# A change to a kernel

A Trainium2 kernel in raw Bass. Each change is traced through the code before it is run; then its result is given, and at the end why.

## The inputs

The reference program's inputs, by name, type and shape:

~~~text
x: float32 [4, 512, 128]
ctx_1024: float32 [4, 154, 128]
g_xattn: float32 [2]
g_ffn: float32 [2]
L0_xattn_Wq: float32 [128, 128]
L0_xattn_bq: float32 [128]
L0_xattn_Wk: float32 [128, 128]
L0_xattn_bk: float32 [128]
L0_xattn_Wv: float32 [128, 128]
L0_xattn_bv: float32 [128]
L0_xattn_Wo: float32 [128, 128]
L0_xattn_bo: float32 [128]
L0_ffn_w_gate: float32 [384, 128]
L0_ffn_w_up: float32 [384, 128]
L0_ffn_w_down: float32 [128, 384]
L1_xattn_Wq: float32 [128, 128]
L1_xattn_bq: float32 [128]
L1_xattn_Wk: float32 [128, 128]
L1_xattn_bk: float32 [128]
L1_xattn_Wv: float32 [128, 128]
L1_xattn_bv: float32 [128]
L1_xattn_Wo: float32 [128, 128]
L1_xattn_bo: float32 [128]
L1_ffn_wf: float32 [128, 128]
L1_ffn_uf: float32 [128, 128]
L1_ffn_bf: float32 [128]
L1_ffn_wi: float32 [128, 128]
L1_ffn_ui: float32 [128, 128]
L1_ffn_bi: float32 [128]
L1_ffn_wc: float32 [128, 128]
L1_ffn_uc: float32 [128, 128]
L1_ffn_bc: float32 [128]
L1_ffn_wo: float32 [128, 128]
L1_ffn_uo: float32 [128, 128]
L1_ffn_bo: float32 [128]
L1_ffn_in_c: float32 [128]
~~~

## The kernel

This version passes the check below. Parts that the changes do not touch are left out, as marked.

~~~python
from contextlib import ExitStack
import numpy as np
import concourse.bass as bass
from concourse import mybir
F32 = mybir.dt.float32
F32R = mybir.dt.float32r
I16 = mybir.dt.int16
U16 = mybir.dt.uint16
ALU = mybir.AluOpType
ACT = mybir.ActivationFunctionType
AX = mybir.AxisListType
P = 128
B, T, C = 4, 512, 128
TT = T // P
S = 154
H, D = 16, 8
G, J = 4, 4
NF = 3
TAIL0 = S - 32
OWN = P - TAIL0
SCALE = float(D) ** -0.5
EPS = 1e-5
NEG = -2.0 ** 126
QMAX = 32767.0
WMAX = 7.0
SMIN = 1e-12
NBLK = 36
PARTS = 3
MAX0 = 96
SLOTS = 20
TILES = H + G
ROUNDS = 6
EARLY, LAST = 3, 13
FIRST_EARLY = 3
FIRST_EARLY_AT = 14
PRING = 8
SRING = 2
MRING = 3
FRING = SRING + MRING + 2
WQ, WV, WO = 0, 1, 2
WL1 = 3
WF, UF, WI, UI, WC, UC, WOUT, UOUT = range(6, 14)
NW = 14
BQ, BF, BI, BC, INC, BK = 0, 2, 3, 4, 5, 6
NCOL = BK + 2 * G
RV, RO, RFO, RG = 0, 2, 4, 5
def max_units(layer):
    units = [(h, J, P) for h in range(0, H, J)] if layer == 1 else []
    first = H if layer == 1 else 0
    return units + [(f, min(3, TT * H - f), S) for f in range(first, TT * H, 3)]
def parts(first, heads):
    cuts = [first] + [f for f in range(first + 1, first + heads) if f % J == 0] + [first + heads]
    return [(a // H, a % H // J, a % J, a - first, b - first) for a, b in zip(cuts, cuts[1:])]
UNITS = [max_units(0), max_units(1)]
# ... lines 55 to 67 left out
def units_before(n):
    return sum(len(UNITS[m // B]) for m in range(n))
PE_PLAN = [(1, "tail0", -1), (3, "tail1", -1), (4, "pre", 2), (8, "pre", 3), (6, "q", 2), (11, "q", 3), (7, "round0", 0), (8, "wo", -1),
# ... lines 71 to 75 left out
ACT_PLAN = [(5, "pre", 2), (6, "q", 2), (14, "top0", 1), (15, "top1", 1), (8, "pre", 3), (11, "q", 3), (16, "post", -1),
            (5, "step0", "first"), (7, "step1", "first"), (9, "step2", "first"),
            (17, "step0", "second"), (18, "step1", "second"), (19, "step2", "second")]
DVE_PLAN = [(0, "stat pre", 2), (3, "pre", 2), (3, "div0", -1), (3, "div1", -1), (5, "div2", -1), (6, "div3", -1),
            (7, "q", 2), (8, "wo", -1), (9, "stat post", -1), (13, "top", 1), (14, "post", -1), (16, "amax", -1),
            (10, "step", "first"), (19, "step", "second")]
STEPS = {(3, "first"): 0, (3, "second"): 1, (4, "first"): 2, (4, "second"): 3}
MISC_USERS = ("wo", "pre", "q", "post", "top")
WEIGHTS_AT = (0, B, 3)
SECOND_Q_AT = (-1, 3)
SECOND_QLOW_AT = (-1, 6)
VALUES_AT = ((0, -1, 5), (0, -1, 9))
FIRST_DIAGONAL_AT = (0, -1, 6)
MASKS_AT = (0, -1, 16)
KRING = 4
NEXT_KEYS_PE = {3: (0, 1, 2, 3, 4), 9: (5, 6, 7)}
NEXT_KEYS_ACT = {4: (0, 1, 2, 3), 7: (4, 5), 10: (6, 7)}
NEXT_KEYS_DVE = {7: (0, 1), 10: (2, 3, 4)}
QLOW_ON_DVE = {(m, b) for m in range(2) for b in range(2)}
QLOW_ON_POOL = [(m, b) for m in range(2) for b in range(B) if (m, b) not in QLOW_ON_DVE]
def ahead(layer):
    return 2
def in_turn(layer, shift, i):
    return i == -1 if shift == 3 else 0 <= i + shift < B and (shift < 2 or i > 0)
def planned(plan, layer, i, slot):
    for at, what, shift in plan:
        if at != slot:
            continue
        if what.startswith(("step", "state")):
            if layer == 1 and (i, shift) in STEPS:
                yield what, STEPS[i, shift]
        elif in_turn(layer, shift, i) and (layer == 0 or what != "amax"):
            yield what, min(i + shift, 2) if shift == 3 else i + shift
def norm_order():
    order = []
    for layer in range(2):
        for i in range(-2, B + 1):
            order += [(kind, layer, b) for kind, b in (("pre", i + 2), ("post", i - 1)) if 0 <= b < B]
    return order
NORMS = norm_order()
NORM_ON_DVE = {("pre", 0, 0), ("pre", 0, 1), ("post", 0, B - 1), ("pre", 1, 0)}
# ... lines 117 to 130 left out
def program(nc, x, w, wkr, ctxT, tailT, wffn, cols, rows, consts, masks, out):
    with ExitStack() as ctx:
        def sb(name, shape, dt=F32):
            return ctx.enter_context(nc.sbuf_tensor("sb_" + name, shape, dt))
        def bank(name):
            return ctx.enter_context(nc.psum_tensor("ps_" + name, [P, 512], F32))
        def sem(name):
            return ctx.enter_context(nc.semaphore(name))
        xr = sb("xr", [P, B * TT, C])
        wsb = sb("wsb", [P, NW, C])
        ctx_sb = sb("ctx", [P, B, S])
        tail_sb = sb("tail", [P, B, P])
        wf_sb = sb("wf", [P, NBLK, 32])
        wabs = sb("wabs", [P, 3, NBLK])
        wkr_sb = sb("wkr", [P, 2, G, P])
        wfT = sb("wfT", [P, 9, C])
        cols_sb = sb("cols", [P, NCOL])
        lcols = sb("lcols", [P, 2 * G])
        hcols = sb("hcols", [P, NCOL])
        rows_sb = sb("rows", [P, 6, C])
        tg = sb("tg", [P, 4])
        bog = sb("bog", [P, 2, C])
        bvt = sb("bvt", [P, 2, C])
        consts_sb = sb("consts", [P, P + 2 + J])
        ident = consts_sb[:, 0:P]
        own = consts_sb[:, P:P + 1]
        lowrow = consts_sb[:, P + 1:P + 2]
        block_of = [consts_sb[:, P + 2 + j:P + 3 + j] for j in range(J)]
        cmask = sb("cmask", [P, 2 * P + 32])
        identr = sb("identr", [P, P], F32R)
        maskr = sb("maskr", [P, 2 * P + 32], F32R)
        maskM, maskT, maskE = maskr[:, 0:P], maskr[:, P:2 * P], maskr[:, 2 * P:2 * P + 32]
        ones = sb("ones", [P, P])
        onesr = sb("onesr", [1, P], F32R)
        bfo = sb("bfo", [1, 2, C], F32R)
        stat6 = sb("stat6", [P, 4, TT, 6])
        mv = sb("mv", [P, 4, TT, 2])
        var = sb("var", [P, 4, TT])
        half = sb("half", [P, TT])
        rstd = sb("rstd", [P, 4, TT])
        nmean = sb("nmean", [P, 4, TT])
        xn = sb("xn", [P, 2, TT, C])
        pnT = sb("pnT", [P, B, T])
        K4 = sb("K4", [P, G, B, S], F32R)
        KT = sb("KT", [P, B, G, P], F32R)
        V4 = sb("V4", [P, B, G, J, 32])
        VT = sb("VT", [P, B, G, 64])
        kh = sb("kh", [P, KRING, 2 * S], F32R)
        tmp = sb("tmp", [P, 2, T])
        vf = tmp
        nm = sb("nm", [P, TT, H])
        nms = sb("nms", [P, TT, 2, J, G], F32R)
        orc = sb("orc", [P, 2, T // 32, 2])
        amax = sb("amax", [P, 5, 12])
        amx = sb("amx", [P, 5])
        sc = sb("sc", [P, 5, 4])
        fac = sb("fac", [P, 2, 2])
        cst = sb("cst", [P, T])
        with ExitStack() as stretch:
            def sb_here(name, shape, dt=F32):
                return stretch.enter_context(nc.sbuf_tensor("sb_" + name, shape, dt))
            q4 = {n: sb_here(f"Q4{n}", [P, G, T], F32R) for n in (1, 2)}
            qh = sb_here("qh", [P, 2, T], F32R)
            ql = sb_here("ql", [P, 2, T], F32R)
            kd = {2: sb_here("Kd2", [P, G, J, S], F32R)}
            xnT = sb_here("xnT", [P, T])
            sb_here("gap0", [P, 96])
            sb_here("gap2", [P, 2 * T])
            xg = sb_here("xg", [P, 2, TT, C])
            q4[0] = sb_here("Q40", [P, G, T], F32R)
            oq = sb_here("oq", [P, 2, T // 32, 2, 16])
            oc = sb_here("oc", [P, T // 32, 2, 2, D])
            oT = sb_here("oT", [P, T])
            pr = sb_here("pr", [P, PRING, T])
            kd[0] = sb_here("Kd0", [P, G, J, S], F32R)
            gt = sb_here("gt", [P, 3, T])
            qf = sb_here("qf", [P, T])
            sb_here("gap1", [P, 608])
            kd[1] = sb_here("Kd1", [P, G, J, S], F32R)
            nil = sb_here("nil", [32, 1, T])
            Q4, Kd = ([tiles[n] for n in range(3)] for tiles in (q4, kd))
            wn16 = gt[:, :, :].rearrange("p k t -> p (k t)").bitcast(I16)[:, 0:NBLK * 32].rearrange("p (n c) -> p n c", c=32)
            yt = pr[:, 0:B, :].rearrange("p b (t c) -> p b t c", c=C)
        with ExitStack() as stretch:
            def sb_here(name, shape, dt=F32):
                return stretch.enter_context(nc.sbuf_tensor("sb_" + name, shape, dt))
            front = sb_here("front", [P, B * T // 2 + B * T])
            n16 = front[:, 0:B * T // 2].bitcast(I16).rearrange("p (b t) -> p b t", b=B)
            xq = front[:, B * T // 2:].rearrange("p (b t) -> p b t", b=B)
            s16 = sb_here("s16", [P, B, NF, T], U16)
            u16 = sb_here("u16", [P, B, NF, T], I16)
            uf = sb_here("uf", [P, B, NF, T])
            gf = sb_here("gf", [P, B, NF, T])
            g16 = sb_here("g16", [P, B, NF, T], I16)
            uabs = front[:, :].bitcast(I16).rearrange("p (b m t) -> p b m t", b=B, m=NF)
            n2abs = s16[:, :, :, :].rearrange("p b m t -> p (b m t)").bitcast(I16).rearrange("p (b m t) -> p b m t", b=B, m=NF)
        score = [bank(f"score{n}") for n in range(SRING)]
        top = [bank(f"top{n}") for n in range(MRING)]
        pv = [bank(f"pv{n}") for n in range(2)]
        misc = bank("misc")
        fbank = score + top + pv
        ybank = score + pv
        kbank = score + top
        dbank = score + pv
        x_in = [sem(f"x_in{b}") for b in range(B)]
        w_in, small_in, k_in, tail_in, wl_in, wf_in, mask_in = (
            sem(n) for n in ("w_in", "small_in", "k_in", "tail_in", "wl_in", "wf_in", "mask_in"))
# ... lines 238 to 252 left out
        nmean_r, xn_r, xnT_r = sem("nmean_r"), sem("xn_r"), sem("xnT_r")
        qh_r, ql_r, qf_r = sem("qh_r"), sem("ql_r"), sem("qf_r")
# ... lines 255 to 263 left out
        am_r, fam_r, amx_r, sc_r = sem("am_r"), sem("fam_r"), sem("amx_r"), sem("sc_r")
        xq_r, g16_r, th_r, g2_r, n2_r, u16_r, o_r, n3_r, xo_r = (
            sem(n) for n in ("xq_r", "g16_r", "th_r", "g2_r", "n2_r", "u16_r", "o_r", "n3_r", "xo_r"))
        n16_r, smax_r = sem("n16_r"), sem("smax_r")
        s16_r, n2a_r = sem("s16_r"), sem("n2a_r")
        xod_r = sem("xod_r")
        uabs_r, n2abs_r = sem("uabs_r"), sem("n2abs_r")
        dmm, x2_r = sem("dmm"), sem("x2_r")
        gmm = sem("gmm")
        gt_r, ct_r, c_r = sem("gt_r"), sem("ct_r"), sem("c_r")
# ... lines 274 to 281 left out
            if kind == "q":
                if name[1:] in QLOW_ON_POOL:
                    return qf_r, QLOW_ON_POOL.index(name[1:]) + 1
                return ql_r, B * name[1] + name[2] + 1
            if kind == "top":
                return nmT_r, G * (B * name[1] + name[2] + 1)
            if kind == "wo":
                return res_r, B * name[1] + name[2] + 1
            if kind == "w":
                return wT_r, name[1] + 1
            return smax_r, name[1] + 1
        block = ctx.enter_context(nc.Block())
        def fill_misc(pe, name):
            if use[name] > 0:
                pe.wait_ge(*misc_read(misc_uses[use[name] - 1]))
        def weight(n):
            return wsb[:, n, :]
        def q_landed(n):
            return q_in[n % 3], 16 * 4 * (n // 3 + 1)
        @block.sync
        def _(sp):
            xd = x.rearrange("b (t p) c -> p b t c", p=P)
            sp.dma_start(xr[:, 0:TT, :], xd[:, 0]).then_inc(x_in[0], 16)
            sp.dma_start(ctx_sb[:, :, :], ctxT).then_inc(k_in, 16)
            sp.dma_start(wkr_sb[:, 0, :, :], wkr[:, 0]).then_inc(k_in, 16)
            sp.dma_start(wsb[:, 0:WL1, :], w[:, 0:WL1, :]).then_inc(w_in, 16)
            sp.dma_start(tail_sb[:, :, :], tailT).then_inc(tail_in, 16)
            for b in range(1, B):
                sp.dma_start(xr[:, TT * b:TT * b + TT, :], xd[:, b]).then_inc(x_in[b], 16)
            sp.dma_start(wf_sb[:, :, :], wffn).then_inc(wf_in, 16)
            sp.dma_start(wsb[:, WL1:NW, :], w[:, WL1:NW, :]).then_inc(wl_in, 16)
            sp.dma_start(wkr_sb[:, 1, :, :], wkr[:, 1]).then_inc(wl_in, 16)
            sp.dma_start(cmask[:, :], masks).then_inc(mask_in, 16)
            def queries(layer, b):
                n = B * layer + b
                if n >= 3:
                    sp.wait_ge(score_r, TILES * (n - 2))
                sp.wait_ge(nil_r, 1)
                if n == 4:
                    sp.wait_ge(o_r, B)
                if n == 5:
                    sp.wait_ge(xod_r, 1)
                    sp.wait_ge(xo_r, B - 1)
                if n == 6:
                    sp.wait_ge(n3_r, B)
                    sp.wait_ge(u16_r, B)
                sp.dma_start(Q4[n % 3][MAX0:P, :, :].bitcast(F32), nil[:, :, :].to_broadcast([32, G, T])).then_inc(q_in[n % 3], 16)
                for a, (src, ready) in enumerate(((qh, qh_r), (ql, ql_r), (qh, qh_r))):
                    sp.wait_ge(ready, n + 1)
                    sp.dma_start(Q4[n % 3][a:MAX0:PARTS, :, :].bitcast(F32),
                                 src[:, n % 2, :].bitcast(F32)).then_inc(q_in[n % 3], 16)
            for layer in range(2):
                for b in range(ahead(layer)):
                    queries(layer, b)
                for i in range(-1, B + 1):
                    if i == -1:
                        queries(layer, 2)
                    if 0 < i < B - 2:
                        queries(layer, i + 2)
            od = out.rearrange("b (t p) c -> p b t c", p=P)
            for b in range(B):
                sp.wait_ge(out_r, b + 1)
                sp.dma_start(od[:, b], xr[:, TT * b:TT * b + TT, :]).then_inc(out_in, 16)
            sp.wait_ge(out_in, 16 * B)
        @block.gpsimd
        def _(pool):
            chained = [0]
            chain = ctx.enter_context(nc.semaphore("pool_chain"))
            def link(ins):
                chained[0] += 1
                ins.then_inc(chain, 1)
                pool.wait_ge(chain, chained[0])
            nmeans = [0]
            pool.memset(half[:, :], -0.5).then_inc(half_r, 1)
            pool.memset(nil[:, :, :], 0.0).then_inc(nil_r, 1)
            def diagonal(layer, b):
                n = B * layer + b
                if n >= 3:
                    pool.wait_ge(score_r, TILES * (n - 2))
                if (layer, b) == (1, 2):
                    pool.wait_ge(dmm, B)
                pool.wait_ge(k4_r, 8 * layer + 8)
                pool.wait_ge(kd_r, n)
                for j in range(J):
# ... lines 366 to 383 left out
            def biases():
                pool.wait_ge(rows_in, 16)
                pool.wait_ge(gates, 1)
                for n in range(2):
                    pool.tensor_scalar(bvt[:, n, :], rows_sb[:, RV + n, :], own[:, 0:1], 1.0, ALU.mult, ALU.mult)\
                        .then_inc(bias_r, 1)
                for n in range(2):
                    pool.tensor_scalar(bog[:, n, :], rows_sb[:, RO + n, :], tg[:, n:n + 1], 1.0, ALU.mult, ALU.mult)\
                        .then_inc(bias_r, 1)
# ... lines 393 to 441 left out
            def q_low(layer, b):
                n = B * layer + b
                pool.wait_ge(qh_r, n + 1)
                pool.wait_ge(qf_r, QLOW_ON_POOL.index((layer, b)) + 1)
                if n >= 2:
                    pool.wait_ge(*q_landed(n - 2))
                pool.tensor_tensor(ql[:, n % 2, :], qf[:, :], qh[:, n % 2, :].bitcast(F32), ALU.subtract).then_inc(ql_r, 1)
            def root(k):
                pool.wait_ge(mv_r, k + 1)
                pool.tensor_scalar(var[:, k % 4, :], mv[:, k % 4, :, 1], EPS, 1.0, ALU.add, ALU.mult).then_inc(var_r, 1)
                pool.wait_ge(var_r, k + 1)
                pool.tensor_tensor(rstd[:, k % 4, :], var[:, k % 4, :], half[:, :], ALU.pow).then_inc(rstd_r, 1)
# ... lines 454 to 500 left out
        def _(act):
# ... lines 502 to 506 left out
            def copy_k(layer, c):
                k = 2 * G * layer + c
                bank_k = kbank[c % len(kbank)]
                act.wait_ge(kmm, k + 1)
                if k >= KRING:
                    act.wait_ge(k4_r, k - KRING + 1)
                col = k // 2
                act.activation(kh[:, k % KRING, :], bank_k[:, 0:2 * S], ACT.Identity, bias=lcols[:, col:col + 1],
                               scale=lowrow).then_inc(kh_r, 1)
            def copy_v(layer, kinds):
                if layer == 1:
                    act.wait_ge(v_r, 1)
                for t in kinds:
                    act.wait_ge(vmm, 2 * layer + t + 1)
                    act.activation(vf[:, t, :], pv[t][:, :], ACT.Copy).then_inc(vf_r, 1)
            def diagonal(layer, b):
                n = B * layer + b
                act.wait_ge(k4_r, 8 * layer + 8)
                act.wait_ge(kd_r, n)
                for j in range(J // 2 if n == 0 else J):
                    ins = act.activation(Kd[n % 3][:, :, j, :], K4[:, :, b, :].bitcast(F32), ACT.Copy, scale=block_of[j])
                ins.then_inc(kd_r, 1)
            def copy_normed(kind, layer, b):
                act.wait_ge(misc_full, use[kind, layer, b] + 1)
                if kind == "pre":
                    if (layer, b) != (0, 0):
                        act.wait_ge(qh_r, B * layer + b)
                    dst = xnT[:, :]
                else:
                    dst = pnT[:, b, :]
                    if layer == 1:
                        act.wait_ge(n16_r, B)
                act.activation(dst, misc[:, :], ACT.Copy).then_inc(xnT_r, 1)
            def copy_q(layer, b):
                n = B * layer + b
                act.wait_ge(misc_full, use["q", layer, b] + 1)
                if n >= 2:
                    act.wait_ge(*q_landed(n - 2))
                act.activation(qh[:, n % 2, :], misc[:, :], ACT.Identity,
                               bias=cols_sb[:, BQ + layer:BQ + layer + 1]).then_inc(qh_r, 1)
                if (layer, b) in QLOW_ON_POOL:
                    act.wait_ge(ql_r, n)
                    act.activation(qf[:, :], misc[:, :], ACT.Identity,
                                   bias=cols_sb[:, BQ + layer:BQ + layer + 1]).then_inc(qf_r, 1)
            def copy_top(layer, b, groups):
                n = B * layer + b
                act.wait_ge(misc_full, use["top", layer, b] + 1)
                if n >= 3:
                    act.wait_ge(score_r, TILES * (n - 2))
                for g in groups:
                    act.activation(Q4[n % 3][MAX0:P, g, :], misc[MAX0:P, :], ACT.Copy).then_inc(nmT_r, 1)
            def exps(layer, b, t):
                k = TILES * (B * layer + b) + t
                act.wait_ge(score_r, k + 1)
                if k >= PRING:
                    m, old = divmod(k - PRING, TILES)
                    act.wait_ge(pv_r, ROUNDS * m + (old // 4 + 1 if old < H else ROUNDS))
                q0 = P if layer == 1 and t >= H else 0
                act.activation(pr[:, k % PRING, q0:T], score[k % SRING][:, q0:T], ACT.Exp, scale=SCALE).then_inc(exp_r, 1)
            def gate_of(b, k):
                act.wait_ge(gmm, 3 * b + k + 1)
                if b > 0:
                    act.wait_ge(c_r, b + 2)
                bias = (hcols[:, BF:BF + 1], hcols[:, BI:BI + 1], cols_sb[:, BC:BC + 1])[k]
                act.activation(gt[:, k, :], top[k][:, :], ACT.Tanh, bias=bias, scale=(0.5, 0.5, 1.0)[k]).then_inc(gt_r, 1)
# ... lines 572 to 585 left out
            for layer in range(2):
# ... lines 587 to 615 left out
                if layer == 0:
                    def evacuate(t):
                        act.wait_ge(fmm, t + 1)
                        dst = gf if t < 12 else uf
                        act.activation(dst[:, t % 12 // 3, t % 3, :], fbank[t % FRING][:, :], ACT.Copy).then_inc(fev, 1)
                    def sigmoid16(c):
                        act.wait_ge(g16_r, c + 1)
                        act.wait_ge(sc_r, 2)
                        act.activation(gf[:, c, :, :], g16[:, c, :, :], ACT.Tanh, scale=sc[:, 1, 3:4]).then_inc(th_r, 1)
                        act.wait_ge(th_r, c + 1)
                        act.activation(s16[:, c, :, :], gf[:, c, :, :], ACT.Copy, bias=32768.0, scale=32768.0)\
                            .then_inc(s16_r, 1)
                    def up16(c):
                        act.wait_ge(sc_r, 3)
                        act.activation(u16[:, c, :, :], uf[:, c, :, :], ACT.Copy, scale=sc[:, 2, 2:3]).then_inc(u16_r, 1)
                    def up_size(c):
                        act.wait_ge(sc_r, 3)
                        act.activation(uabs[:, c, :, :], uf[:, c, :, :], ACT.Abs, scale=sc[:, 2, 2:3]).then_inc(uabs_r, 1)
                    def product_size(c):
                        act.wait_ge(sc_r, 4)
                        act.activation(n2abs[:, c, :, :], gf[:, c, :, :], ACT.Abs, scale=sc[:, 3, 3:4]).then_inc(n2abs_r, 1)
                    def product16(c):
                        act.wait_ge(sc_r, 4)
                        act.activation(g16[:, c, :, :], gf[:, c, :, :], ACT.Copy, scale=sc[:, 3, 3:4]).then_inc(n2a_r, 1)
                    def product(c):
                        act.wait_ge(n3_r, c + 1)
                        act.activation(gf[:, c, :, :], n2abs[:, c, :, :], ACT.Copy, scale=sc[:, 4, 1:2]).then_inc(xo_r, 1)
                    copy_v(1, (0, 1))
                    for c in range(1, B):
                        act.wait_ge(n16_r, c + 1)
                        act.activation(xq[:, c, :], n16[:, c, :], ACT.Copy, scale=sc[:, 0, 1:2]).then_inc(xq_r, 1)
                    for t in range(12):
                        evacuate(t)
                    evacuate(12)
                    sigmoid16(0)
                    evacuate(13)
                    sigmoid16(1)
                    for t in (14, 15):
                        evacuate(t)
                    sigmoid16(2)
                    for t in range(16, 24):
                        evacuate(t)
                    sigmoid16(3)
                    for c in range(B):
                        up_size(c)
                    for c in range(B):
                        product_size(c)
                    up16(0)
                    up16(1)
                    product16(2)
                    up16(2)
                    product16(3)
                    up16(3)
                    product(1)
                    product(2)
                    product(3)
                    copy_normed("pre", 1, 0)
                    copy_q(1, 0)
                    copy_normed("pre", 1, 1)
                    copy_q(1, 1)
                    diagonal(1, 1)
            for b in range(B):
                act.wait_ge(ymm, b + 1)
                act.activation(yt[:, b, :, :], ybank[b][:, :], ACT.Tanh).then_inc(y_r, 1)
        @block.tensor
        def _(pe):
            def keys(layer, c):
                ring = len(kbank)
                k = 2 * G * layer + c
                if layer == 1 and c == 0:
                    pe.wait_ge(wl_in, 32)
                    pe.wait_ge(top_red, units_before(B))
                    pe.wait_ge(exp_r, TILES * B)
                if c >= ring:
                    pe.wait_ge(k4_r, k - ring + 1)
                part = c % 2
                pe.matmul(kbank[c % ring][:, 0:2 * S], wkr_sb[:, layer, c // 2, :],
                          ctx_sb[:, 2 * part:2 * part + 2, :], start=True, stop=True).then_inc(kmm, 1)
            def values(layer, kinds):
                pe.wait_ge(tail_in, 16)
                pe.wait_ge(*((w_in, 16) if layer == 0 else (wl_in, 32)))
                if layer == 1:
                    pe.wait_ge(pvx, 2 * B)
                for t in kinds:
                    for b in range(B):
                        keys = (ctx_sb[:, b, 0:P], tail_sb[:, b, :])[t]
                        ins = pe.matmul(pv[t][:, P * b:P * b + P], keys, weight(WL1 * layer + WV), start=True, stop=True)
                    ins.then_inc(vmm, 1)
            def turn_normed(kind, layer, b):
                k = norm_no[kind, layer, b]
                pe.wait_ge(xn_r, k + 1)
                fill_misc(pe, (kind, layer, b))
                for t in range(TT):
                    ins = pe.transpose(misc[:, P * t:P * t + P], xn[:, kind == "post", t, :], ident[:, :])
                ins.then_inc(misc_full, 1)
            def project_q(layer, b):
                pe.wait_ge(xnT_r, norm_no["pre", layer, b] + 1)
                fill_misc(pe, ("q", layer, b))
                pe.matmul(misc[:, :], weight(WL1 * layer + WQ), xnT[:, :], start=True, stop=True).then_inc(misc_full, 1)
            def scores_for_top(layer, b, u):
                n = B * layer + b
# ... lines 717 to 737 left out
            def turn_top(layer, b):
                n = B * layer + b
                pe.wait_ge(nms_r, n + 1)
                fill_misc(pe, ("top", layer, b))
                for t in range(TT):
                    ins = pe.matmul(misc[MAX0:P, P * t:P * t + P], nms[:, t, :, :, :].rearrange("p a j g -> p (a j g)").bitcast(F32),
                                    ident[:, :], start=True, stop=True)
                ins.then_inc(misc_full, 1)
# ... lines 746 to 788 left out
            def project_out(layer, b):
                n = B * layer + b
                pe.wait_ge(oT_r, n + 1)
                fill_misc(pe, ("wo", layer, b))
                for t in range(TT):
                    ins = pe.matmul(misc[:, P * t:P * t + P], oT[:, P * t:P * t + P], weight(WL1 * layer + WO),
                                    start=True, stop=True)
                ins.then_inc(misc_full, 1)
            def state(b, k):
                if k == 0:
                    pe.wait_ge(c_r, b + 2)
                    pe.wait_ge(top_red, units_before(2 * B))
                if b > 0:
                    pe.wait_ge(gt_r, 3 * b - 2 + k)
                pe.matmul(top[k][:, :], weight((UF, UI, UC)[k]), cst[:, :], start=True, stop=False, skip_group_check=True)
            def step(b, k):
                if k == 0:
                    pe.wait_ge(xnT_r, norm_no["post", 1, b] + 1)
                pe.matmul(top[k][:, :], weight((WF, WI, WC)[k]), pnT[:, b, :], start=False, stop=True,
                          skip_group_check=True).then_inc(gmm, 1)
            def outputs_x(b):
                if b == 0:
                    pe.wait_ge(bfo_r, 3)
                    pe.wait_ge(exp_r, 2 * TILES * B)
                if b == 2:
                    pe.wait_ge(pvx, 2 * 2 * B)
                for a in range(2):
                    pe.matmul(ybank[b][:, :], onesr[:, :], bfo[:, a:a + 1, :].to_broadcast([1, TT, C]),
                              start=(a == 0), stop=False, skip_group_check=True)
                for t in range(TT):
                    pe.matmul(ybank[b][:, P * t:P * t + P], pnT[:, b, P * t:P * t + P], weight(WOUT),
                              start=False, stop=False, skip_group_check=True)
            def turn_weights():
                pe.wait_ge(wq_r, 1)
                for k in range(3):
                    fill_misc(pe, ("w", k))
                    for m in range(4 * k, min(4 * k + 4, 9)):
                        blk = wf_sb[:, 4 * m:4 * m + 4, :].rearrange("p a c -> p (a c)")
                        ins = pe.transpose(misc[:, P * (m % 4):P * (m % 4) + P], blk, ident[:, :])
                    ins.then_inc(misc_full, 1)
            def global_top(k):
                pe.wait_ge(amx_r, k + 1)
                fill_misc(pe, ("gb", k))
                pe.matmul(misc[:, 0:P], amx[:, k:k + 1].to_broadcast([P, P]), ident[:, :], start=True, stop=True)\
                    .then_inc(misc_full, 1)
            def keep_warm(n):
                for _ in range(n):
                    pe.matmul(top[0][:, 0:256], wfT[:, 0, :], wfT[:, 0:2, :], start=True, stop=True,
                              skip_group_check=True)
            def down(c):
                pe.wait_ge(*((xo_r, c) if c > 0 else (xod_r, 1)))
                for t in range(TT):
                    for m in range(NF):
                        ins = pe.matmul(dbank[c][:, P * t:P * t + P], gf[:, c, m, P * t:P * t + P],
                                        wfT[:, 6 + m, :], start=(t == 0 and m == 0), stop=(m == NF - 1),
                                        skip_group_check=True)
                ins.then_inc(dmm, 1)
            pe.wait_ge(k_in, 32)
            keys(0, 0)
            keys(0, 1)
            pe.wait_ge(small_in, 32)
            turn_normed("pre", 0, 0)
            for c in (2, 3, 4):
                keys(0, c)
            pe.wait_ge(w_in, 16)
            project_q(0, 0)
            for c in (5, 6, 7):
                keys(0, c)
            turn_normed("pre", 0, 1)
            for layer in range(2):
                for i in range(-1, B + 1):
                    for slot in range(SLOTS):
                        if 0 <= i < B and slot < TILES:
                            scores(layer, i, slot)
                        for b, u in units_at(layer, i, slot):
                            scores_for_top(layer, b, u)
                        for what, b in planned(PE_PLAN, layer, i, slot):
                            if what in ("pre", "post"):
                                turn_normed(what, layer, b)
                            elif what == "q":
                                project_q(layer, b)
                            elif what == "top":
                                turn_top(layer, b)
                            elif what == "wo":
                                project_out(layer, b)
                            elif what.startswith("round"):
                                weigh(layer, b, int(what[5]))
                            elif what.startswith("tail"):
                                weigh(layer, b, 4 + int(what[4]))
                            elif what.startswith("state"):
                                state(b, int(what[5]))
                            else:
                                step(b, int(what[4]))
                        if (i, slot) == SECOND_Q_AT:
                            project_q(layer, 1)
                        if (layer, i, slot) in VALUES_AT:
                            values(0, (VALUES_AT.index((layer, i, slot)),))
                        if (layer, i) == (1, B) and slot in (3, 4, 9):
                            outputs_x((3, 4, 9).index(slot))
                        if (layer, i) == (0, B):
                            for c in NEXT_KEYS_PE.get(slot, ()):
                                keys(1, c)
                            if slot == 9:
                                values(1, (0, 1))
                        if (layer, i, slot) == WEIGHTS_AT:
                            turn_weights()
                if layer == 0:
                    pe.wait_ge(ones_r, 1)
                    pe.wait_ge(wT_r, 3)
                    pe.wait_ge(pvx, 2 * B)
                    pe.wait_ge(exp_r, TILES * B)
                    global_top(0)
                    pe.wait_ge(k4_r, 4 * G)
                    pe.wait_ge(vf_r, 4)
                    for t in range(24):
                        c, m = t % 12 // 3, t % 3
                        if t < 12 and m == 0:
                            pe.wait_ge(xq_r, c + 1)
                        if t >= FRING:
                            pe.wait_ge(fev, t - FRING + 1)
                        pe.matmul(fbank[t % FRING][:, :], wfT[:, 3 * (t // 12) + m, :], xq[:, c, :],
                                  start=True, stop=True).then_inc(fmm, 1)
                        if t == 12:
                            global_top(1)
                    for k in range(2, 4):
                        global_top(k)
                    pe.wait_ge(fev, 24)
                    pe.wait_ge(o_r, 2)
                    keep_warm(6)
                    global_top(4)
                    keep_warm(2)
                    pe.wait_ge(sc_r, 5)
                    keep_warm(4)
                    for c in range(3):
                        down(c)
                    turn_normed("pre", 1, 0)
                    project_q(1, 0)
                    down(3)
                    turn_normed("pre", 1, 1)
                    pe.wait_ge(const_r, 2)
                    pe.wait_ge(x2_r, 2)
            outputs_x(B - 1)
            pe.wait_ge(c_r, B + 2)
            for b in range(B):
                for t in range(TT):
                    ins = pe.matmul(ybank[b][:, P * t:P * t + P], cst[:, P * t:P * t + P], weight(UOUT),
                                    start=False, stop=True, skip_group_check=True)
                ins.then_inc(ymm, 1)
        @block.vector
        def _(dve):
            chained = [0]
            chain = ctx.enter_context(nc.semaphore("chain"))
            def link(ins):
                chained[0] += 1
                ins.then_inc(chain, 1)
                dve.wait_ge(chain, chained[0])
            def keys(layer, c):
                k = 2 * G * layer + c
                g, part = divmod(c, 2)
                dve.wait_ge(kh_r, k + 1)
                if k == 2 * G:
                    dve.wait_ge(kd_r, B)
                    dve.wait_ge(kt_r, 1)
                dst = K4[:, g, 2 * part:2 * part + 2, :].rearrange("p b s -> p (b s)")
                dve.scalar_tensor_tensor(out=dst, in0=kbank[c % len(kbank)][:, 0:2 * S],
                                         scalar=cols_sb[:, BK + k // 2:BK + k // 2 + 1],
                                         in1=kh[:, k % KRING, :].bitcast(F32), op0=ALU.add,
                                         op1=ALU.subtract).then_inc(k4_r, 1)
            def weights():
                dve.wait_ge(wf_in, 16)
                link(dve.tensor_reduce(wabs[:, 0, :], wf_sb[:, :, :], AX.X, ALU.max, apply_absolute_value=True))
                link(dve.tensor_scalar(wabs[:, 1, :], wabs[:, 0, :], 1.0 / WMAX, SMIN, ALU.mult, ALU.max))
                link(dve.reciprocal(wabs[:, 2, :], wabs[:, 1, :]))
                wide = [P, NBLK, 32]
                link(dve.tensor_tensor(wn16[:, :, :], wf_sb[:, :, :],
                                       wabs[:, 2, :].unsqueeze(2).to_broadcast(wide), ALU.mult))
                link(dve.tensor_scalar(wn16[:, :, :], wn16[:, :, :], WMAX, -WMAX - 1.0, ALU.min, ALU.max))
                dve.tensor_tensor(wf_sb[:, :, :], wn16[:, :, :],
                                  wabs[:, 1, :].unsqueeze(2).to_broadcast(wide), ALU.mult).then_inc(wq_r, 1)
            def norm_stats(kind, layer, b):
                k = norm_no[kind, layer, b]
                if (kind, layer) == ("pre", 0):
                    dve.wait_ge(x_in[b], 16)
                elif kind == "pre":
                    dve.wait_ge(x2_r, b + 1)
                else:
                    dve.wait_ge(res_r, B * layer + b + 1)
                for t in range(TT):
                    ins = dve.bn_stats(stat6[:, k % 4, t, :], xr[:, TT * b + t, :])
                link(ins)
                for t in range(TT):
                    ins = dve.bn_aggr(mv[:, k % 4, t, :], stat6[:, k % 4, t, :])
                ins.then_inc(mv_r, 1)
            def norm(kind, layer, b):
                if (kind, layer, b) not in NORM_ON_DVE:
                    return
                k = norm_no[kind, layer, b]
                dve.wait_ge(mv_r, k + 1)
                dve.wait_ge(rstd_r, k + 1)
                if B * layer + b > 0:
                    dve.wait_ge(xnT_r, norm_no[kind, (B * layer + b - 1) // B, (b - 1) % B] + 1)
                for t in range(TT):
                    ins = dve.tensor_scalar(xn[:, kind == "post", t, :], xr[:, TT * b + t, :], mv[:, k % 4, t, 0:1],
                                            rstd[:, k % 4, t:t + 1], ALU.subtract, ALU.mult)
                ins.then_inc(xn_r, 1)
            def normed_max(b):
                dve.wait_ge(xn_r, norm_no["post", 0, b] + 1)
                dve.tensor_reduce(amax[:, 0, b:b + 1], xn[:, 1, :, :], AX.XY, ALU.max,
                                  apply_absolute_value=True).then_inc(am_r, 1)
            def q_low(layer, b):
                n = B * layer + b
                if (layer, b) not in QLOW_ON_DVE:
                    return
                dve.wait_ge(qh_r, n + 1)
                if n >= 2:
                    dve.wait_ge(*q_landed(n - 2))
                dve.scalar_tensor_tensor(out=ql[:, n % 2, :], in0=misc[:, :],
                                         scalar=cols_sb[:, BQ + layer:BQ + layer + 1],
                                         in1=qh[:, n % 2, :].bitcast(F32), op0=ALU.add,
                                         op1=ALU.subtract).then_inc(ql_r, 1)
            def take_top(layer, b, u):
                k = units_before(B * layer + b) + u
                f0, heads, keys = UNITS[layer][u]
                if u == 0 and k > 0:
                    dve.wait_ge(nms_r, B * layer + b)
                dve.wait_ge(top_r, k + 1)
                dve.tensor_reduce(nm[:, :, :].rearrange("p t h -> p (t h)")[:, f0:f0 + heads],
                                  top[k % MRING][:, 0:keys * heads].rearrange("p (h k) -> p h k", h=heads),
                                  AX.X, ALU.max, negate=True).then_inc(top_red, 1)
            def split_top(layer, b):
                n = B * layer + b
                dve.wait_ge(top_red, units_before(n + 1))
                src = nm[:, :, :].rearrange("p t (g j) -> p t j g", g=G)
                part = [nms[:, :, a, :, :] for a in range(2)]
                if n > 0:
                    dve.wait_ge(nmT_r, G * n)
                dve.tensor_copy(part[0], src).then_inc(nmh_r, 1)
                dve.wait_ge(nmh_r, n + 1)
                dve.tensor_tensor(part[1], src, part[0].bitcast(F32), ALU.subtract).then_inc(nms_r, 1)
# ... lines 1028 to 1045 left out
            def residual(layer, b):
                n = B * layer + b
                dve.wait_ge(misc_full, use["wo", layer, b] + 1)
                dve.wait_ge(xg_r, n + 1)
                dve.scalar_tensor_tensor(out=xr[:, TT * b:TT * b + TT, :].rearrange("p t c -> p (t c)"),
                                         in0=misc[:, :], scalar=tg[:, layer:layer + 1],
                                         in1=xg[:, n % 2, :, :].rearrange("p t c -> p (t c)"),
                                         op0=ALU.mult, op1=ALU.add).then_inc(res_r, 1)
# ... lines 1054 to 1065 left out
            def part_max(k, n_parts):
                dve.wait_ge(*((am_r, B), (fam_r, 12), (fam_r, 24), (am_r, 2 * B), (o_r, B))[k])
                dve.tensor_reduce(amx[:, k:k + 1], amax[:, k, 0:n_parts], AX.X, ALU.max).then_inc(amx_r, 1)
            def whole_top(k):
                dve.wait_ge(misc_full, use["gb", k] + 1)
                dve.tensor_reduce(sc[:, k, 0:1], misc[:, 0:P], AX.X, ALU.max).then_inc(smax_r, 1)
                dve.wait_ge(smax_r, k + 1)
            def factor(k, raw, a, b=None):
                first = fac[:, k, 0:1]
                if b is None:
                    link(dve.tensor_scalar(first, a, raw, None, ALU.mult))
                else:
                    link(dve.tensor_scalar(first, a, b, None, ALU.mult))
                link(dve.tensor_scalar(fac[:, k, 1:2], first, 1.0 / QMAX, None, ALU.mult))
            def scale_of(k):
                f = fac[:, max(k - 3, 0), :]
                link(dve.tensor_scalar(sc[:, k, 1:2], sc[:, k, 0:1], f[:, 1:2] if k >= 3 else 1.0 / QMAX, SMIN,
                                       ALU.mult, ALU.max))
                ins = dve.reciprocal(sc[:, k, 2:3], sc[:, k, 1:2])
                if k >= 3:
                    link(ins)
                    ins = dve.tensor_scalar(sc[:, k, 3:4], sc[:, k, 2:3], f[:, 0:1], None, ALU.mult)
                elif k == 1:
                    link(ins)
                    ins = dve.tensor_scalar(sc[:, k, 3:4], sc[:, k, 1:2], 0.5, None, ALU.mult)
                ins.then_inc(sc_r, 1)
                dve.wait_ge(sc_r, k + 1)
            def ffn():
                flat = lambda t, c: t[:, c, :, :].rearrange("p m t -> p (m t)")
                def whole_max(k, c, src):
                    dve.tensor_reduce(amax[:, k, c:c + 1], flat(src, c), AX.X, ALU.max,
                                      apply_absolute_value=True).then_inc(am_r, 1)
                def absmax(t):
                    dve.wait_ge(fev, t + 1)
                    src = gf if t < 12 else uf
                    dve.tensor_reduce(amax[:, 1 + t // 12, t % 12:t % 12 + 1], src[:, t % 12 // 3, t % 3, :], AX.X, ALU.max,
                                      apply_absolute_value=True).then_inc(fam_r, 1)
                def gate16(c):
                    dve.wait_ge(fev, 3 * c + 3)
                    dve.tensor_scalar(flat(g16, c), flat(gf, c), sc[:, 1, 2:3], None, ALU.mult).then_inc(g16_r, 1)
                def gated(c):
                    dve.wait_ge(s16_r, c + 1)
                    dve.wait_ge(g16_r, c + 1)
                    dve.tensor_tensor(flat(gf, c), flat(g16, c), flat(s16, c), ALU.mult).then_inc(g2_r, 1)
                def gated_max(c):
                    dve.wait_ge(g2_r, c + 1)
                    whole_max(3, c, gf)
                def product16(c):
                    dve.tensor_scalar(flat(g16, c), flat(gf, c), sc[:, 3, 3:4], None, ALU.mult).then_inc(n2_r, 1)
                def outer(c):
                    dve.wait_ge(uabs_r, c + 1)
                    dve.wait_ge(n2abs_r, c + 1)
                    dve.tensor_tensor_reduce(out=flat(uabs, c), in0=flat(n2abs, c), in1=flat(uabs, c), scale=1.0, scalar=0.0,
                                             op0=ALU.mult, op1=ALU.max, accum_out=amax[:, 4, c:c + 1]).then_inc(o_r, 1)
                def last16(c):
                    dve.wait_ge(*((n2_r, c + 1) if c < 2 else (n2a_r, c - 1)))
                    dve.wait_ge(u16_r, c + 1)
                    dve.scalar_tensor_tensor(out=flat(n2abs, c), in0=flat(g16, c), scalar=sc[:, 4, 3:4], in1=flat(u16, c),
                                             op0=ALU.mult, op1=ALU.mult).then_inc(n3_r, 1)
                def ffn_residual(c):
                    dve.wait_ge(dmm, c + 1)
                    xc = xr[:, TT * c:TT * c + TT, :].rearrange("p t c -> p (t c)")
                    dve.scalar_tensor_tensor(out=xc, in0=dbank[c][:, :], scalar=tg[:, 2:3], in1=xc,
                                             op0=ALU.mult, op1=ALU.add).then_inc(x2_r, 1)
                part_max(0, B)
                for c in (5, 6, 7):
                    keys(1, c)
                whole_top(0)
                scale_of(0)
                for c in range(B):
                    dve.wait_ge(xnT_r, norm_no["post", 0, B - 1] + 1)
                    dve.tensor_scalar(n16[:, c, :], pnT[:, c, :], sc[:, 0, 2:3], None, ALU.mult).then_inc(n16_r, 1)
                    if c == 0:
                        dve.wait_ge(n16_r, c + 1)
                        dve.tensor_scalar(xq[:, c, :], n16[:, c, :], sc[:, 0, 1:2], None, ALU.mult).then_inc(xq_r, 1)
                for t in range(12):
                    absmax(t)
                part_max(1, 12)
                whole_top(1)
                scale_of(1)
                gate16(0)
                absmax(12)
                gate16(1)
                gate16(2)
                absmax(13)
                factor(0, 2.0 ** -16, sc[:, 1, 1:2])
                gated(0)
                gated_max(0)
                gate16(3)
                gated(1)
                gated_max(1)
                for t in range(14, 24):
                    absmax(t)
                part_max(2, 12)
                gated(2)
                whole_top(2)
                scale_of(2)
                gated_max(2)
                gated(3)
                gated_max(3)
                part_max(3, B)
                whole_top(3)
                scale_of(3)
                product16(0)
                factor(1, 1.0, sc[:, 3, 1:2], sc[:, 2, 1:2])
                for c in range(B):
                    outer(c)
                part_max(4, B)
                product16(1)
                whole_top(4)
                scale_of(4)
                last16(0)
                dve.wait_ge(n3_r, 1)
                dve.tensor_scalar(flat(gf, 0), flat(n2abs, 0), sc[:, 4, 1:2], None, ALU.mult).then_inc(xod_r, 1)
                last16(1)
                last16(2)
                ffn_residual(0)
                norm_stats("pre", 1, 0)
                last16(3)
                norm("pre", 1, 0)
                ffn_residual(1)
                norm_stats("pre", 1, 1)
                ffn_residual(2)
                q_low(1, 0)
                norm("pre", 1, 1)
                ffn_residual(3)
            dve.memset(ones[:, :], 1.0).then_inc(ones_r, 1)
            dve.wait_ge(ones_r, 1)
            norm_stats("pre", 0, 0)
            dve.wait_ge(small_in, 32)
            dve.tensor_scalar(lcols[:, :], cols_sb[:, BK:BK + 2 * G], lowrow, None, ALU.mult).then_inc(lcol_r, 1)
            norm("pre", 0, 0)
            keys(0, 0)
            keys(0, 1)
            norm_stats("pre", 0, 1)
            keys(0, 2)
            keys(0, 3)
            norm("pre", 0, 1)
            keys(0, 4)
            q_low(0, 0)
            for c in (5, 6, 7):
                keys(0, c)
            dve.wait_ge(k4_r, 8)
            for j in (2, 3):
                ins = dve.tensor_scalar(Kd[0][:, :, j, :], K4[:, :, 0, :].bitcast(F32), block_of[j], None, ALU.mult)
            ins.then_inc(kd0_r, 1)
            for layer in range(2):
                for i in range(-1, B + 1):
                    for slot in range(SLOTS):
                        if (i, slot) == (-1, 0):
                            norm_stats("pre", layer, 2)
                        for b, u in units_at(layer, i, slot):
                            take_top(layer, b, u)
                        for what, b in planned(DVE_PLAN, layer, i, slot):
                            if what.startswith("stat"):
                                norm_stats(what[5:], layer, b)
                            elif what.startswith("div"):
                                divide(layer, b, int(what[3]))
                            elif what == "wo":
                                residual(layer, b)
                            elif what in ("pre", "post"):
                                norm(what, layer, b)
                            elif what == "amax":
                                normed_max(b)
# ... lines 1230 to 1242 left out
                    if layer == 0 and i == B - 1:
# ... lines 1244 to 1253 left out
                        for wu in (UF, UI, UC, UOUT):
                            ins = dve.tensor_scalar(wsb[:, wu, :], wsb[:, wu, :], 0.5, None, ALU.mult)
                        ins.then_inc(c_r, 1)
                if layer == 0:
# ... lines 1258 to 1264 left out
_WEIGHTS = ["L0_xattn_Wq", "L0_xattn_Wv", "L0_xattn_Wo", "L1_xattn_Wq", "L1_xattn_Wv", "L1_xattn_Wo",
            "L1_ffn_wf", "L1_ffn_uf", "L1_ffn_wi", "L1_ffn_ui", "L1_ffn_wc", "L1_ffn_uc", "L1_ffn_wo",
            "L1_ffn_uo"]
def constants():
    a = np.arange(P)
    ident = np.eye(P)
    top = np.where(a[None, :] > a[:, None], NEG, 0.0)
    main = np.where(a[:, None] > a[None, :], NEG, 0.0)
    tail = np.where((a % 32)[:, None] > np.arange(32)[None, :] + OWN, NEG, 0.0)
    own = (a % 32 >= OWN)[:, None]
    low = ((a < MAX0) & (a % PARTS == 2))[:, None]
    head = np.where(a < MAX0, a // PARTS // D, a % H // G)[:, None] == np.arange(J)[None, :]
    return tuple(np.concatenate(parts, axis=1).astype(np.float32) for parts in ((ident, own, low, head), (top, main, tail)))
def kernel(**inputs):
# ... lines 1279 to 1296 left out
    tail = np.zeros((C, B, 4, 32), np.float32)
    tail[:, :, :, OWN:] = ctx[:, :, None, P:]
    wffn = [np.asarray(inputs[f"L0_ffn_w_{n}"]).reshape(NF, P, C).transpose(1, 0, 2).reshape(P, -1) for n in ("gate", "up")]
    wffn.append(np.asarray(inputs["L0_ffn_w_down"]))
# ... lines 1301 to 1319 left out
    args = [nc.dram_tensor(k, v.shape, F32, kind="ExternalInput").ap() for k, v in arrays.items()]
    out = nc.dram_tensor("out", (B, T, C), F32, kind="ExternalOutput").ap()
# ... lines 1322 to 1325 left out
~~~

## The check

Each version is built for the chip and then run in the instruction-level simulator with its race detector on. The run must end, and the outputs must be finite and agree with the reference within bounds. A version can fail by a data race, a semaphore race, a deadlock, NaN or inf, wrong values, a read of memory that it has not written, or a refusal by the build. The simulator fills memory that was never written with NaN and refuses most reads of bytes that still belong to an earlier tile.

## Change 1, to the kernel above

~~~diff
--- before.py
+++ after.py
@@ -320,8 +320,8 @@
                 if n == 4:
                     sp.wait_ge(o_r, B)
                 if n == 5:
-                    sp.wait_ge(xod_r, 1)
-                    sp.wait_ge(xo_r, B - 1)
+                    sp.wait_ge(xod_r, 2)
+                    sp.wait_ge(xo_r, 2)
                 if n == 6:
                     sp.wait_ge(n3_r, B)
                     sp.wait_ge(u16_r, B)
@@ -668,7 +668,6 @@
                     up16(3)
                     product(1)
                     product(2)
-                    product(3)
                     copy_normed("pre", 1, 0)
                     copy_q(1, 0)
                     copy_normed("pre", 1, 1)
@@ -835,14 +834,15 @@
                 for _ in range(n):
                     pe.matmul(top[0][:, 0:256], wfT[:, 0, :], wfT[:, 0:2, :], start=True, stop=True,
                               skip_group_check=True)
-            def down(c):
-                pe.wait_ge(*((xo_r, c) if c > 0 else (xod_r, 1)))
-                for t in range(TT):
+            def down(c, tiles=range(TT)):
+                pe.wait_ge(*((xod_r, 1 + c // 3) if c in (0, 3) else (xo_r, c)))
+                for t in tiles:
                     for m in range(NF):
                         ins = pe.matmul(dbank[c][:, P * t:P * t + P], gf[:, c, m, P * t:P * t + P],
                                         wfT[:, 6 + m, :], start=(t == 0 and m == 0), stop=(m == NF - 1),
                                         skip_group_check=True)
-                ins.then_inc(dmm, 1)
+                if t == TT - 1:
+                    ins.then_inc(dmm, 1)
             pe.wait_ge(k_in, 32)
             keys(0, 0)
             keys(0, 1)
@@ -919,10 +919,13 @@
                     keep_warm(2)
                     pe.wait_ge(sc_r, 5)
                     keep_warm(4)
-                    for c in range(3):
-                        down(c)
+                    down(0)
+                    down(1)
+                    down(2, (0, 1))
                     turn_normed("pre", 1, 0)
+                    down(2, (2,))
                     project_q(1, 0)
+                    down(2, (3,))
                     down(3)
                     turn_normed("pre", 1, 1)
                     pe.wait_ge(const_r, 2)
@@ -1117,6 +1120,9 @@
                     dve.wait_ge(n2abs_r, c + 1)
                     dve.tensor_tensor_reduce(out=flat(uabs, c), in0=flat(n2abs, c), in1=flat(uabs, c), scale=1.0, scalar=0.0,
                                              op0=ALU.mult, op1=ALU.max, accum_out=amax[:, 4, c:c + 1]).then_inc(o_r, 1)
+                def scaled(c):
+                    dve.wait_ge(n3_r, c + 1)
+                    dve.tensor_scalar(flat(gf, c), flat(n2abs, c), sc[:, 4, 1:2], None, ALU.mult).then_inc(xod_r, 1)
                 def last16(c):
                     dve.wait_ge(*((n2_r, c + 1) if c < 2 else (n2a_r, c - 1)))
                     dve.wait_ge(u16_r, c + 1)
@@ -1175,14 +1181,14 @@
                 whole_top(4)
                 scale_of(4)
                 last16(0)
-                dve.wait_ge(n3_r, 1)
-                dve.tensor_scalar(flat(gf, 0), flat(n2abs, 0), sc[:, 4, 1:2], None, ALU.mult).then_inc(xod_r, 1)
+                scaled(0)
                 last16(1)
                 last16(2)
                 ffn_residual(0)
                 norm_stats("pre", 1, 0)
+                norm("pre", 1, 0)
                 last16(3)
-                norm("pre", 1, 0)
+                scaled(3)
                 ffn_residual(1)
                 norm_stats("pre", 1, 1)
                 ffn_residual(2)
~~~

### Trace

**Step 1. The hunks.**
- Sync queue, n == 5: `xod_r` goes from 1 to 2 and `xo_r` from B-1 = 3 to 2, ahead of the DMAs into Q4[2].
- Scalar: `product(3)` is removed. It waited for `n3_r` >= 4, read n2abs[3], wrote gf[3] and raised `xo_r`.
- Tensor, `down`: takes a list of tiles; c = 3 waits for `xod_r` >= 2; `dmm` rises only when the last t is 3.
- Tensor order: `down(2)` is split around `turn_normed("pre", 1, 0)` and `project_q(1, 0)`.
- Vector: new `scaled(c)` for c = 0 and 3.
- Vector order: `norm("pre", 1, 0)` now comes before `last16(3)`; `scaled(3)` follows.

**Step 2. Counts of `xod_r` and `xo_r`.** `scaled(0)` and `scaled(3)` raise `xod_r` to 1 and 2. `product(1)` and `product(2)` raise `xo_r` to 1 and 2. `down(0)` needs xod 1+0 = 1, `down(1)` needs xo 1, `down(2)` needs xo 2, `down(3)` needs xod 1+1 = 2. The sync queue asks for 2 and 2. Every printed target is reachable, and each semaphore keeps one incrementing engine.

**Step 3. Accumulation in the split `down(2)`.** dbank[2] is pv[0]. `start=(t == 0 and m == 0)` is true only in the first call. Tiles 1, 2 and 3 write columns 128.., 256.. and 384.. whose bits that start cleared, so m = 0 overwrites and m = 1, 2 add. The matmuls in between go to misc, another bank, so the bits in pv[0] stay. t ends at 1, 2 and 3 in the three calls, so `dmm` rises once. For the other c, t ends at 3. This is sound.

**Step 4. Is there a cycle?** Vector: `last16(2)`, then `ffn_residual(0)` waits dmm 1, which needs only `scaled(0)`. Then come stats, norm (pool's root), `last16(3)` and `scaled(3)`. `ffn_residual(1)` waits dmm 2, from `down(1)`, which needs `product(1)` and n3_r 2. PE reaches `turn_normed` after `down(2, (0, 1))`, needing n3_r 3, which was raised before the norm. `project_q` needs scalar's `copy_normed`, free after `product(2)`. `ffn_residual(2)` waits dmm 3, after `project_q`. `q_low(1, 0)` needs qh_r 5 from `copy_q`. No circle shows.

**Step 5. Operands of `scaled(3)`.** It reads n2abs[3] as int16 and writes gf[3] as fp32 in SBUF with a pointer scalar, the same form as c = 0. It waits `n3_r` >= 4 for `last16(3)`. gf[3] was earlier read by scalar's `product16(3)`; `last16(3)` waits n2a_r 2, and the vector queue passes that wait first. The write is legal and ordered.

**Step 6. What did the removed block hold back?** `product(3)` had `act.wait_ge(n3_r, c + 1)`, that is n3_r >= 4. Every later scalar write therefore came after `last16(3)`. The next is `copy_normed("pre", 1, 0)`, which writes xnT, then `copy_q(1, 0)`, which writes qh[0]. Do these share bytes with what `last16(3)` or `scaled(3)` uses? The two stretches overlay one another, so the layout is needed, in fp32 words from their common base.

First stretch: Q41 0..2048, Q42 2048..4096, qh 4096..5120, ql 5120..6144, Kd2 (4·4·154 = 2464) 6144..8608, xnT 8608..9120, gap0 9120..9216, gap2 to 10240, xg to 11264, Q40 to 13312.

Second stretch: front 0..3072, s16 (12288 bytes = 3072 words) 3072..6144, u16 6144..9216, uf 9216..15360, gf 15360..21504.

The waits agree with this placing. n = 4 goes to Q41 over uabs and waits `o_r`. n = 5 goes to Q42 over n2abs[0] and the start of n2abs[1], and waits for their readers. n = 6 goes to Q40 over uf and waits `u16_r`.

**Step 7. The n = 5 wait again.** Q42 at 2048..4096 meets n2abs[0] (3072..3840) and n2abs[1] (3840..4608). Their last readers are `scaled(0)` and `product(1)`, both covered by 2 and 2.

**Step 8. qh and ql.** qh[0] at 4096..4608 lies in n2abs[1], whose reader `product(1)` is covered: `copy_q(1, 0)` waits `misc_full` from `project_q(1, 0)`, and PE waited there for the `xnT_r` of `copy_normed("pre", 1, 0)`, which follows `product(1)` on scalar. ql[0] at 5120..5632 meets n2abs[2] and [3]. `q_low(1, 0)` waits qh_r 5, raised by scalar after `product(2)`, and comes after `scaled(3)` on the vector queue, with `norm_stats("pre", 1, 1)` between, whose wait for x2_r 2, raised by `ffn_residual(1)` after `scaled(3)`, covers that read. Neither gives a finding.

**Step 9. xnT.** One u16 chunk is 3·512·2 bytes = 768 words, so u16[3] occupies 8448..9216. xnT occupies 8608..9120, wholly inside it. `last16(3)` reads it: `in1=flat(u16, c)`. Nothing before `last16(3)` stops that being its live data.

What orders scalar's write of xnT after that read? `copy_normed` waits `misc_full` for use ("pre", 1, 0) and `qh_r` >= 4, the latter from layer 0. The `misc_full` increment comes from `turn_normed`, which waits `xn_r` for this norm and `fill_misc`. `xn_r` is raised by `norm("pre", 1, 0)`, which now comes *before* `last16(3)`. PE's earlier waits reach n3_r 3 through xo_r 2. Scalar's own last wait is n3_r >= 3 in `product(2)`. Nothing in this chain requires n3_r 4. Formerly two things closed it: `last16(3)` preceded the norm on vector, and scalar waited n3_r 4. Both are gone.

The misc predecessor consulted by `fill_misc` is global_top(4), whose reader finished before `last16(0)`; `misc_plan` is partly left out, but no use between them is printed on the PE queue here. That cannot supply n3_r 4.

**Step 10. Do they overlap in time?** `last16(3)` follows the norm directly on vector. It takes 1536 elements, at 0.96 GHz about 1.6 µs or more. Four transposes on a PE that has little else ahead, then a scalar copy of 512 elements, can begin within that span. Even if the copy came late, no semaphore orders the pair. Any fp32 words of xnT landing early would also spoil the u16 factors.

**Step 11. Remaining place.** `diagonal(1, 1)` on scalar writes Kd2 at 6144..8608, also over u16. It follows `copy_q(1, 1)`, which needs the norm of (1, 1), issued after `last16(3)` on vector. That one is ordered.

**Step 12. Weighing.** Counts, accumulation and progress hold. One fault stands: scalar's write of xnT against vector's read of u16[3] on the same SBUF bytes, unordered on every schedule. Spoiled values could follow, but the race detector should meet the conflict first. The forecast is a data race.

Verdict before the run: it fails with a data race (chance of passing: 4 in 100).

### Result

The version failed with a data race.

~~~text
RaceCondition: Single-core race (core 0)
WRITE(sb_xnT) without proper synchronization with prior op READ(sb_u16) which is DVE instruction #336, but this WRITE is only synchronized with DVE instructions through #335.
Prior Instruction I-3733 : DVE TensorScalarPtr wait:S[u16_r]>=4 out=[dt.int16@sb_s16_set+4608:[[6144, 128], [1, 1536]]] in=[dt.int16@sb_g16_set+4608:[[6144, 128], [1, 1536]], dt.float32@sb_sc_set+19:[[20, 128], [1, 1]], dt.int16@sb_u16_set+4608:[[6144, 128], [1, 1536]]] op0=AluOpType.mult reverse0=False op1=AluOpType.mult reverse1=False apply_transpose=False is_tensor_scalar_addr=False is_scalar_tensor_tensor=True is_tensor_tensor_scan=False negate_second_output=False  update:S[n3_r]++1
Current Instruction I-1084 : ACT Activation wait:S[qh_r]>=4 out=[dt.float32@sb_xnT_set:[[512, 128], [1, 512]]] in=[dt.float32@ps_misc_set:[[512, 128], [1, 512]], 0, 1, 0] func=ActivationFunctionType.Copy  update:S[xnT_r]++1
~~~

## Trying a fix

Step 9 found this: ACT's I-1084 writes xnT over u16[3], which `last16(3)`, DVE #336, still reads, and ACT is synchronized only through #335. ACT needs n3_r at 4 before that copy; waiting there keeps the early norm and both new splits.

~~~diff
--- before.py
+++ after.py
@@ -669,4 +669,5 @@
                     product(1)
                     product(2)
+                    act.wait_ge(n3_r, B)
                     copy_normed("pre", 1, 0)
                     copy_q(1, 0)
~~~

The wait puts the xnT copy, and all later ACT writes, after the fourth `n3_r` increment, raised by `last16(3)`. No cycle follows: that instruction needs `n2a_r` 2 and `u16_r` 4, both raised earlier on ACT, and the norm before it does not need the copy. The remaining risk is a second overlay conflict hidden in left-out lines. A pass is likely. Chance of passing: 88 in 100.

The patched version passed the check.

The pass confirms that the wait orders the copy after `last16(3)` and that no cycle or second fault shows in the simulator; the patched version was not run on a chip. It cures the fault. What it gives up is any overlap of ACT's `xnT` copy with `last16(3)`; the norm still comes before `last16(3)` on the vector queue, and the transposes may still overlap it. A `pe.wait_ge(n3_r, B)` before `turn_normed("pre", 1, 0)` would order it too, but would hold the transposes as well.

## Why change 1 failed

Two engines that use the same bytes, one of them writing, need a semaphore chain between them. The Trainium skill's architecture overview agrees for the chip: engines run in parallel, and unsynchronised access to the same memory is a real hazard. Before the change, `last16(3)` ahead of the norm and the wait in `product(3)` each supplied it. An early copy could spoil factors of `last16(3)`; wrong values on a chip: not run.

The trace in hindsight. Step 9 decided it, on the layout of step 6. Recounted: Kd2 2464 words, a u16 chunk 768 words, u16 at 6144..9216, `xod_r` 2, `xo_r` 2, one `dmm` increment for the split `down(2)`; all agree. One reason proves false: step 11 places the norm of (1, 1) on vector, but `NORM_ON_DVE` does not hold ("pre", 1, 1), so vector's `norm("pre", 1, 1)` returns at once. Its conclusion stands: `norm_stats("pre", 1, 1)` follows `last16(3)` on vector, and PE's `down(3)`, which waits for `xod_r` 2 from `scaled(3)`, comes before `turn_normed("pre", 1, 1)`.

Step 10's claim that the copy "can begin within that span" was an estimate; the missing order did not depend on it. Step 9 also leaned on the order of the misc uses, whose construction is left out; the name `misc_plan` stands in no printed line, where `fill_misc` reads `misc_uses`. The patched version keeps the split `down(2)`, the new counts and the early norm, and adds one wait on scalar. Its pass supports steps 2 to 5, 7 and 8 in the simulator; for step 11 it is no separate test, since the added wait also orders `diagonal(1, 1)` after `last16(3)`.

To carry over. When work moves to another engine or an instruction is reordered in a kernel whose tiles overlay one another, list the waits and the queue order that the change takes away, and check every later access of the engines that relied on them against the bytes that the delayed instruction still uses, wherever one of the two writes.
